# A change to a kernel

A Trainium2 kernel in raw Bass. Each change is traced through the code before it is run; then its result is given, and at the end why.

## The inputs

From the reference program:

~~~python
kernel_name = 'mk_vit_tower_cls_d1_tok_img256_r4_bac19c'
~~~

The reference program's inputs, by name, type and shape:

~~~text
x: float32 [8, 64, 128, 64]
cls_tok: float32 [1, 1, 64]
L0_tok_W: float32 [64, 1152]
L0_attn_WQ: float32 [64, 64]
L0_attn_WK: float32 [64, 64]
L0_attn_WV: float32 [64, 64]
L0_ffn_Wr: float32 [64, 8]
L0_ffn_br: float32 [8]
L0_ffn_W1: float32 [8, 64, 64]
L0_ffn_b1: float32 [8, 64]
L0_ffn_g1: float32 [8, 64]
L0_ffn_be1: float32 [8, 64]
L0_ffn_m1: float32 [8, 64]
L0_ffn_v1: float32 [8, 64]
L0_ffn_W2: float32 [8, 64, 64]
L0_ffn_b2: float32 [8, 64]
L0_ffn_g2: float32 [8, 64]
L0_ffn_be2: float32 [8, 64]
L0_ffn_m2: float32 [8, 64]
L0_ffn_v2: float32 [8, 64]
L0_ffn_Wo: float32 [8, 64, 64]
L0_ffn_bo: float32 [8, 64]
~~~

## The kernel

This version passes the check below. Parts that the changes do not touch are left out, as marked.

~~~python
from contextlib import ExitStack
import numpy as np
import concourse.bass as bass
from concourse import mybir
F32 = mybir.dt.float32
F32R = mybir.dt.float32r
ALU = mybir.AluOpType
ACT = mybir.ActivationFunctionType
AX = mybir.AxisListType.X
NB, C, T, V = 8, 64, 128, 64
D = 64
NTOK = 16
PATCH = 16
STEP = 8
S = V * NTOK
NT = S // 128
# ... lines 17 to 20 left out
NEXP, NPAIR = 8, 4
CH = 512
QG = 4
# ... lines 24 to 36 left out
def tower(nc, x, cls_tok, tok_W, WQ, WK, WV, Wr, br, W1, b1, g1, be1, m1, v1,
          W2, b2, g2, be2, m2, v2, Wo, bo, ident_in, dft_in, out):
    ctx = ExitStack()
    def sb(name, shape, dt=F32):
        return ctx.enter_context(nc.sbuf_tensor(name, shape, dt))
# ... lines 42 to 45 left out
    with ctx:
# ... lines 47 to 52 left out
        xc = sb("xc", [128, NT, D])
        sq = sb("sq", [128, NT, D])
        e32 = [sb(f"e32_{i}", [128, NT, D]) for i in range(2)]
# ... lines 56 to 60 left out
        facc = sb("facc", [128, 1, CH])
        eT = [sb(f"eT{i}", [128, CH]) for i in range(2)]
# ... lines 63 to 69 left out
        UT = sb("UT", [128, CH])
        U2 = [sb("U0", [128, CH]), UT]
# ... lines 72 to 74 left out
        E2T = sb("E2T", [128, NB, CH])
# ... lines 76 to 78 left out
        ident = sb("ident", [128, 128])
# ... lines 80 to 85 left out
        WVT = sb("WVT", [128, D])
# ... lines 87 to 99 left out
        WrB = sb("WrB", [128, 2 * NEXP])
# ... lines 101 to 112 left out
        st = sb("st", [128, 4, NT])
        st2 = sb("st2", [128, 4, NT])
        pz = sb("pz", [128, 5, QG])
        pzl = sb("pzl", [128, 5, QG])
# ... lines 117 to 122 stand in the diff
        h2c = sb("h2c", [8, D])
        ccx = sb("ccx", [8, D])
        e2c = sb("e2c", [8, D])
        e2cT = sb("e2cT", [64, 8])
        h1c = sb("h1c", [128, NPAIR, 8])
        t2c = sb("t2c", [64, NEXP, 8])
# ... lines 129 to 132 left out
        EPs = EP[:, :, :].rearrange("p a n -> p (a n)")
        Wraw = EPs[:, 2496:2496 + NF * C].rearrange("p (f c) -> p f c", c=C)
        turn = EPs[:, 0:2496].rearrange("p (a d) -> p a d", d=D)
        sumO = xc2[:, 0:5, :]
# ... lines 137 to 142 stand in the diff
              [EPs[:, CH * e:CH * e + CH] for e in range(NEXP)]]
        yT = [UT, Z[:, 0:CH]]
        Sp = [pb(f"Sp{i}", [128, 2 * CH]) for i in range(2)]
        PTB = pb("PTB", [128, 2 * CH])
        PTp = [PTB[:, CH * i:CH * i + CH] for i in range(2)]
        MM = pb("MM", [128, 2 * CH])
        M0, M1 = MM[:, 0:CH], MM[:, CH:2 * CH]
        L1p = [[Sp[i][:, CH * c:CH * c + CH] for c in range(2)] for i in range(2)]
# ... lines 151 to 153 left out
        ld_first, ld_w0, ld_w, ld_ffn, ld_bn, st_cls = (
            sem(n) for n in "ld_first ld_w0 ld_w ld_ffn ld_bn st_cls".split())
        ld_x = [sem(f"ld_x{q}") for q in range(2)]
        ld_xa = [sem(f"ld_xa{q}") for q in range(2)]
        eye2_done, turn_low, turn_high, turn_pad, wodd_ready, wevn_ready, odd_done = (
            sem(n) for n in "eye2_done turn_low turn_high turn_pad wodd_ready wevn_ready odd_done".split())
        y_ready, z_done, zt_ready, h_done = (
            sem(n) for n in "y_ready z_done zt_ready h_done".split())
        n1_sum, n1_mean, n1_cent, n1_sq, n1_ss, n1_var, n1_rstd = (
            sem(n) for n in "n1_sum n1_mean n1_cent n1_sq n1_ss n1_var n1_rstd".split())
        e_done, sr_ready, sr_done, r0_done = (
            sem(n) for n in "e_done sr_ready sr_done r0_done".split())
        et_ready, et_done, g_ready, g0_done, g1_done = (
            sem(n) for n in "et_ready et_done g_ready g0_done g1_done".split())
        s_ready, negm_done, exp_done, tri_done, p_done, pt_ready, pt_done = (
            sem(n) for n in "s_ready negm_done exp_done tri_done p_done pt_ready pt_done".split())
        u_ready, u_done, o_ready, p0_arg, p0_exp, p0_done, tot_done, rinv_done = (
            sem(n) for n in "u_ready u_done o_ready p0_arg p0_exp p0_done tot_done rinv_done".split())
        left_done = sem("left_done")
        a0_done, ot_done, pv_done, pvs_done, h2_done = (
            sem(n) for n in "a0_done ot_done pv_done pvs_done h2_done".split())
        n2_sum, n2_mean, n2_cent, n2_sq, n2_ss, n2_var, n2_rstd = (
            sem(n) for n in "n2_sum n2_mean n2_cent n2_sq n2_ss n2_var n2_rstd".split())
        e2_done, facc_done, e2t_ready, e2t_done = (
            sem(n) for n in "e2_done facc_done e2t_ready e2t_done".split())
        passed_pool, passed_dve, passed_pe = (
            sem(n) for n in "passed_pool passed_dve passed_pe".split())
        l1_ready, h1_done, l2_ready, t_done = (
            sem(n) for n in "l1_ready h1_done l2_ready t_done".split())
        l3_ready, y_done, ysum_done, tr_ready, o_done, hw_done = (
            sem(n) for n in "l3_ready y_done ysum_done tr_ready o_done hw_done".split())
        oc_done = sem("oc_done")
        st_out = [sem(f"st_out{i}") for i in range(2)]
        once = {
            "pool_steps": """const_set const_set const_set const_set ag_z gwp_z bo_z wr_z u0_z pick_made pick_made pick_made c_var c_rstd bn_var bn_m bn_rstd bn_scale bn_ms bn_shift
                bn_c2z bn_diag bn_w2
# ... lines 190 to 201 stand in the diff
        def nth(step, n):
            engine, = (steps for steps in once.values() if step in steps)
            return [0, *(place + 1 for place, name in enumerate(engine) if name == step)][max(n, 0)]
        def up_to_last(batches):
# ... lines 206 to 218 left out
        NCH = 12
# ... lines 220 to 227 left out
        def tile_of(p, down):
            return NT - 1 - p if down else p
        def chunks_at(p, down):
            if not down:
                return chunks(p)
            t = NT - 1 - p
# ... lines 234 to 240 stand in the diff
        @block.sync
        def _(sp):
            sp.dma_start(ident[:, :], ident_in).then_inc(ld_first, 16)
# ... lines 244 to 268 left out
            for s in range(2):
                sp.dma_start(Wof[64:128, 1 - s:NEXP:2, :], Wo.rearrange("(a s) h k -> s h a k", s=2)[s, :, :, :]).then_inc(ld_ffn, 16)
            sp.wait_ge(pool_steps, nth("wr_z", 1))
            for c in range(2):
                sp.dma_start(WrB[64 * c:64 * c + 64, NEXP * c:NEXP * c + NEXP], Wr).then_inc(ld_ffn, 16)
# ... lines 274 to 293 left out
        def _(pool):
# ... lines 295 to 370 left out
            def ln2_rstd(b):
                pool.wait_ge(n2_ss, at(b + 1))
                pool.sem_inc(passed_pool)
                pool.tensor_scalar(st2[:, 2, :], st2[:, 1, :], 1.0 / D, EPS_LN, ALU.mult, ALU.add).then_inc(n2_var, 1)
                pool.wait_ge(n2_var, at(b + 1))
                pool.sem_inc(passed_pool)
                pool.tensor_tensor(st2[:, 3, :], st2[:, 2, :], cst[:, 8:8 + NT], ALU.pow).then_inc(n2_rstd, 1)
            def feat_sum(b):
                pool.wait_ge(e2t_done, at(b + 1))
                pool.sem_inc(passed_pool)
                pool.wait_ge(facc_done, at(b + 1))
                pool.sem_inc(passed_pool)
                pool.tensor_tensor(facc[:, :, :], facc[:, :, :], E2T[:, bass.ds(b, 1), :], ALU.add).then_inc(facc_done, 1)
# ... lines 384 to 409 left out
            def last_batch(b):
                tri(b, 2, True)
                tri(b, 3, True)
                add_class(b - 1, 1)
# ... lines 414 to 425 stand in the diff
                pool.wait_ge(pv_done, 2 * b + order + 1)
                hb = Hb(b, QG * g, QG)
                pool.tensor_tensor(hb, hb, pv[:, :, :], ALU.add).then_inc(pvs_done, 1)
            def class_h():
                pool.wait_ge(dve_steps, nth("k_a0", 1))
                pool.tensor_tensor(ccx[:, :], v0B[0:8, :], clsS[:, 6:7].to_broadcast([8, D]), ALU.mult).then_inc(pool_steps, 1)
                pool.wait_ge(pool_steps, nth("k_h1", 1))
                pool.tensor_tensor(h2c[:, :], ccx[:, :], c0B[0:8, :], ALU.add).then_inc(pool_steps, 1)
            def class_rstd():
                pool.wait_ge(dve_steps, nth("k_ss", 1))
                pool.tensor_scalar(clsS[:, 10:11], clsS[:, 9:10], 1.0 / D, EPS_LN, ALU.mult, ALU.add).then_inc(pool_steps, 1)
                pool.wait_ge(pool_steps, nth("k_var", 1))
                pool.tensor_tensor(clsS[:, 11:12], clsS[:, 10:11], cst[0:8, 8:9], ALU.pow).then_inc(pool_steps, 1)
# ... lines 439 to 444 left out
            with pool.Fori(0, NB // 2 - 2) as j:
                pairs(2 * j + 1)
                pairs(2 * j + 2)
# ... lines 448 to 454 stand in the diff
                pool.wait_ge(pool_steps, nth("t_var" + name, 1))
                pool.tensor_tensor(st[:, 3, half], st[:, 2, half], cst[:, 8:8 + QG], ALU.pow).then_inc(pool_steps, 1)
            def resid(b, c):
                hb = Hb(b, QG * c, QG)
                pool.tensor_tensor(hb, hb, wob[:, QG * c:QG * c + QG, :], ALU.add).then_inc(hw_done, 1)
            pool.wait_ge(dve_steps, nth("c_m", 2))
            pool.wait_ge(dve_steps, nth("q_wc", 1))
            pool.tensor_tensor(t2c[:, :, :], t2c[:, :, :], bc(gw9[0:64, NT, :], 8), ALU.mult).then_inc(pool_steps, 1)
            pool.wait_ge(dve_steps, nth("q_wbc", 1))
            pool.tensor_tensor(h2c[:, :], h2c[:, :], wob[0:8, NT, :], ALU.add).then_inc(hw_done, 1)
# ... lines 465 to 468 left out
        def _(act):
            def copy(dst, src):
                return act.activation(dst, src, ACT.Copy)
# ... lines 472 to 474 left out
            act.dma_start(c0B[:, :], cls_tok[0, :, :].to_broadcast([128, D])).then_inc(ld_w, 16)
# ... lines 476 to 478 left out
            copy(sumO[:, 0:4, :], Sp[0][:, 0:4 * D].rearrange("p (r d) -> p r d", d=D)).then_inc(odd_done, 1)
            copy(sumO[64:128, 4, :], Sp[0][64:128, 4 * D:5 * D]).then_inc(odd_done, 1)
            act.wait_ge(dve_steps, nth("c_cent", 1))
            act.activation(e0B[:, :], c1B[:, :], ACT.Square).then_inc(act_steps, 1)
            act.wait_ge(pe_steps, nth("a_ready", 1))
            for i in range(2):
                copy(A32[:, i, :], M1[:, 0:D]).then_inc(act_steps, 1)
            copy(AT32[:, :], M1[0:64, D:2 * D]).then_inc(act_steps, 1)
            copy(WVT[:, :], M1[:, 2 * D:3 * D]).then_inc(act_steps, 1)
# ... lines 488 to 517 left out
            def expo(b, q, p, down=False):
                act.wait_ge(negm_done, at(8 * b + p + 1))
                act.wait_ge(p_done, at(8 * b + p - 1))
                t = tile_of(p, down)
                n = 128 * t
                act.activation(EP[:, p % 2, n:n + 128], W4[p % 4][:, n:n + 128], ACT.Exp, bias=negm[q][:, t:t + 1],
                               scale=-1.0).then_inc(exp_done, 1)
                if t > 0:
                    act.activation(EP[:, p % 2, 0:n], W4[p % 4][:, 0:n], ACT.Exp, bias=negm[q][:, t:t + 1],
                                   scale=-1.0).then_inc(left_done, 1)
            def pt_copy(b, p, down=False):
                t = tile_of(p, down)
                for i, k0, n in chunks_at(p, down):
                    act.wait_ge(pt_ready, at(NCH * b + i + 1))
                    g, tq = t // QG, t % QG
                    if t in ((QG - 1,) if down else (0, QG)):
                        act.wait_ge(u_ready, at(2 * (b - 1) + g + 1))
                    copy((PTd if down and g else PT[g])[:, k0:k0 + n, 128 * tq:128 * tq + 128],
                         PTp[i % 2][:, 0:128 * n].rearrange("p (k q) -> p k q", q=128)).then_inc(pt_done, 1)
# ... lines 537 to 548 left out
            def ln2_sq(b):
                act.wait_ge(n2_cent, at(b + 1))
                act.wait_ge(e2t_ready, at(b))
                act.activation(e232[:, :, :], xc2[:, :, :], ACT.Square).then_inc(n2_sq, 1)
            def e2t_copy(b, bank):
                act.wait_ge(e2t_ready, at(b + 1))
                copy(E2T[:, bass.ds(b, 1), :], bank[:, 0:CH].unsqueeze(1)).then_inc(e2t_done, 1)
            def h1_wide(n):
                b, p = n // NPAIR, n % NPAIR
                act.wait_ge(l1_ready, 2 * n + 2)
                if b > 3:
                    act.wait_ge(l2_ready, 8 * (b - 4) + 2 * p + 2)
                act.activation(h1[b % 4][:, :, p, :], l1_bank(n)[:, :].rearrange("p (c s) -> p c s", c=2), ACT.Relu,
                               bias=c1[:, p:p + 1], scale=s1[:, p:p + 1]).then_inc(h1_done, 2)
# ... lines 563 to 657 left out
            pairs(NB - 2, 0, y_next=False)
            b = NB - 1
            def last_sq(name, half):
                act.wait_ge(dve_steps, nth("t_cent" + name, 1))
# ... lines 662 to 669 stand in the diff
            pt_copy(b, 2, True)
            pt_copy(b, 3, True)
# ... lines 672 to 710 stand in the diff
            h1_wide(10)
            h1_wide(11)
            act.wait_ge(pe_steps, nth("q_wT", 1))
            copy(wT[:, 0:256], M0[:, 0:256]).then_inc(act_steps, 1)
            copy(wTc[:, :], M0[0:NEXP, 256:384]).then_inc(act_steps, 1)
            for i in range(NPAIR):
                act.wait_ge(pe_steps, nth("q_bc", i + 1))
                copy(WB[:, 2 * i:2 * i + 2, :], Sp[i % 2][:, :].rearrange("p (e s) -> p e s", e=2)).then_inc(act_steps, 1)
            def y_copy(b):
                act.wait_ge(l3_ready, at(4 * b + 4))
                act.wait_ge(tr_ready, at(b - 1))
                copy(yT[b % 2][:, :], Q0 if b == NB - 1 else M1).then_inc(y_done, 1)
# ... lines 723 to 728 stand in the diff
                    h1_wide(n)
            y_copy(NB - 1)
        @block.vector
        def _(dve):
            dve.wait_ge(ld_first, 32)
            dve.tensor_tensor(eye2[:, :], ident[:, 0:D], ident[:, D:2 * D], ALU.add).then_inc(eye2_done, 1)
# ... lines 735 to 739 left out
            dve.reduce_sum(st[:, 0, 0:1], c0B[:, :], AX).then_inc(dve_steps, 1)
            dve.wait_ge(dve_steps, nth("c_sum", 1))
            dve.tensor_scalar(st[:, 0, 0:1], st[:, 0, 0:1], -1.0 / D, None, ALU.mult).then_inc(dve_steps, 1)
            dve.wait_ge(dve_steps, nth("c_mean", 1))
            dve.tensor_scalar(c1B[:, :], c0B[:, :], st[:, 0, 0:1], None, ALU.add).then_inc(dve_steps, 1)
# ... lines 745 to 747 left out
            dve.tensor_tensor(Wef[:, 0:4, 0, :], sumE[:, 0:4, :], sumO[:, 0:4, :], ALU.add).then_inc(dve_steps, 1)
# ... lines 749 to 751 left out
            dve.reduce_sum(st[:, 1, 0:1], e0B[:, :], AX).then_inc(dve_steps, 1)
            dve.wait_ge(pool_steps, nth("c_rstd", 1))
            dve.tensor_scalar(e0B[:, :], c1B[:, :], st[:, 3, 0:1], None, ALU.mult).then_inc(dve_steps, 1)
            def ln1_centre(b):
                dve.wait_ge(h_done, at(b + 1))
                dve.sem_inc(passed_dve)
                dve.reduce_sum(st[:, 0, :], Hb(b), AX).then_inc(n1_sum, 1)
                dve.wait_ge(n1_sum, at(b + 1))
                dve.tensor_scalar(st[:, 0, :], st[:, 0, :], -1.0 / D, None, ALU.mult).then_inc(n1_mean, 1)
                dve.wait_ge(n1_mean, at(b + 1))
                dve.tensor_tensor(xc[:, :, :], Hb(b), bc(st[:, 0, :], D), ALU.add).then_inc(n1_cent, 1)
# ... lines 763 to 775 left out
            def smax(b, q, p, down=False):
                dve.wait_ge(s_ready, at(8 * b + p + 1))
                if p < 4:
                    dve.wait_ge(pt_ready, at(NCH * (b - 1) + 2 * p + 6))
                else:
                    dve.wait_ge(pt_ready, at(NCH * b + (2 * p - 6 if down else p - 3)))
                t = tile_of(p, down)
                dve.tensor_scalar(W4[p % 4], Sp[p % 2][:, :], -SCALE, sr[q][:, place(t), 0:1], ALU.mult, ALU.min,
                                  accum_out=negm[q][:, t:t + 1]).then_inc(negm_done, 1)
            def mask(b, q, p, down=False):
                dve.wait_ge(tri_done, at(8 * b + p + 1))
                t = tile_of(p, down)
                if t > 0:
                    dve.wait_ge(left_done, at(7 * b + p + (1 if down else 0)))
                n = 128 * (t + 1)
                dve.scalar_tensor_tensor(out=W4[p % 4][:, 0:n], in0=W4[p % 4][:, 0:n], scalar=0.0, in1=EP[:, p % 2, 0:n],
                                         op0=ALU.not_equal, op1=ALU.mult,
                                         accum_out=rsum[q][:, t:t + 1]).then_inc(p_done, 1)
            def class_arg(b, q, g, order=None, pz=pz):
                order = g if order is None else order
                ts = slice(QG * g, QG * g + QG)
                dve.wait_ge(negm_done, at(8 * b + 4 * order + 4))
                dve.scalar_tensor_tensor(out=pz[:, 0, :], in0=sr[q][:, g:NT:2, 0], scalar=-1.0, in1=negm[q][:, ts],
                                         op0=ALU.mult, op1=ALU.add).then_inc(p0_arg, 1)
# ... lines 800 to 819 left out
            def ln2_centre(b):
                dve.wait_ge(h2_done, at(2 * b + 2))
                dve.sem_inc(passed_dve)
                dve.reduce_sum(st2[:, 0, :], Hb(b), AX).then_inc(n2_sum, 1)
                dve.wait_ge(n2_sum, at(b + 1))
                dve.tensor_scalar(st2[:, 0, :], st2[:, 0, :], -1.0 / D, None, ALU.mult).then_inc(n2_mean, 1)
                dve.wait_ge(n2_mean, at(b + 1))
                dve.tensor_tensor(xc2[:, :, :], Hb(b), bc(st2[:, 0, :], D), ALU.add).then_inc(n2_cent, 1)
            def ln2_ss(b):
                dve.wait_ge(n2_sq, at(b + 1))
                dve.reduce_sum(st2[:, 1, :], e232[:, :, :], AX).then_inc(n2_ss, 1)
            def ln2_e(b):
                dve.wait_ge(n2_rstd, at(b + 1))
                dve.tensor_tensor(e2tok, xc2[:, :, :].rearrange("p (c i) d -> p c i d", c=2),
                                  st2[:, 3, :].rearrange("p (c i) -> p c i", c=2).unsqueeze(3).to_broadcast([128, 2, QG, D]),
                                  ALU.mult).then_inc(e2_done, 1)
# ... lines 836 to 840 left out
            def class_max():
                dve.wait_ge(pe_steps, nth("k_r0T", 1))
                dve.tensor_reduce(clsS[:, 0:1], M0[0:8, 0:128], AX, ALU.min).then_inc(dve_steps, 1)
                dve.wait_ge(dve_steps, nth("k_max", 1))
                dve.tensor_scalar(clsS[:, 1:2], w00[0:8, 0:1], -SCALE, clsS[:, 0:1], ALU.mult, ALU.min).then_inc(dve_steps, 1)
                dve.wait_ge(dve_steps, nth("k_max2", 1))
                dve.scalar_tensor_tensor(out=clsS[:, 2:3], in0=w00[0:8, 0:1], scalar=SCALE, in1=clsS[:, 1:2],
                                         op0=ALU.mult, op1=ALU.add).then_inc(dve_steps, 1)
# ... lines 849 to 865 left out
            def class_ss():
                dve.wait_ge(act_steps, nth("k_sq", 1))
                dve.reduce_sum(clsS[:, 9:10], e2c[:, :], AX).then_inc(dve_steps, 1)
# ... lines 869 to 941 left out
            def last_centre(name, half):
                dve.tensor_scalar(st[:, 0, half], st[:, 0, half], -1.0 / D, None, ALU.mult).then_inc(dve_steps, 1)
                dve.wait_ge(dve_steps, nth("t_mean" + name, 1))
                dve.tensor_tensor(xc[:, half, :], Hb(b, half.start, QG), bc(st[:, 0, half], D), ALU.add).then_inc(dve_steps, 1)
            def last_ss(name, half):
                dve.wait_ge(act_steps, nth("t_sq" + name, 1))
                dve.reduce_sum(st[:, 1, half], sq[:, half, :], AX).then_inc(dve_steps, 1)
            def last_add(t, pz_, o):
                dve.scalar_tensor_tensor(out=H[:, b, D * t:D * t + D], in0=o, scalar=pz_[:, 3, t % QG:t % QG + 1],
                                         in1=H[:, b, D * t:D * t + D], op0=ALU.mult, op1=ALU.add,
                                         accum_out=st[:, 0, t:t + 1]).then_inc(dve_steps, 1)
            def last_e(c, half):
                dve.wait_ge(pool_steps, nth("t_rstd" + "BA"[c], 1))
                return dve.tensor_tensor(eltok[:, c, :, :], xc[:, half, :], bc(st[:, 3, half], D), ALU.mult)
            A, B = slice(QG, NT), slice(0, QG)
            class_arg(b - 1, 0, 1)
            smax(b, 1, 2, True)
            smax(b, 1, 3, True)
            mask(b, 1, 2, True)
            p0_rest(b - 1, 0, 1)
# ... lines 962 to 1025 stand in the diff
                                  bc(negc2[0:64, s:NEXP:2], 8), ALU.max).then_inc(dve_steps, 1)
            dve.wait_ge(act_steps, nth("q_exp", 1))
            dve.reduce_sum(gs9[:, 1, :], gl9[:, :, :], AX).then_inc(dve_steps, 1)
            dve.wait_ge(dve_steps, nth("q_sum", 1))
            dve.reciprocal(gs9[:, 2, :], gs9[:, 1, :]).then_inc(dve_steps, 1)
            dve.wait_ge(dve_steps, nth("q_rc", 1))
            for r in range(2):
                dve.tensor_tensor(gwp[:, :, r, 0:2 * NEXP].rearrange("p i (c e) -> p i c e", c=2),
# ... lines 1034 to 1036 left out
            dve.tensor_tensor(gw9[:, NT:NT + 1, :], gl9[:, NT:NT + 1, :], bc(gs9[:, 2, NT:NT + 1], NEXP), ALU.mult).then_inc(dve_steps, 1)
# ... lines 1038 to 1046 left out
            def y_sum(b):
                dve.wait_ge(y_done, at(b + 1))
                dve.tensor_tensor(yT[b % 2][:, :], yP[b // (NB - 1)][0], yT[b % 2][:, :], ALU.add).then_inc(ysum_done, 1)
            def out_add(b):
# ... lines 1051 to 1053 left out
                dve.tensor_tensor(O32[b % 2][:, :, :].rearrange("p (c i) d -> p i c d", c=2),
                                  yP[b // (NB - 1)][0].rearrange("p (i c d) -> p i c d", c=2, d=D),
                                  Hb(b).rearrange("p (c i) d -> p i c d", c=2), ALU.add).then_inc(o_done, 1)
# ... lines 1057 to 1078 left out
        def _(pe):
            ON = dict(start=True, stop=True)
# ... lines 1081 to 1149 left out
            def g_pair(b, q, late=0):
                pe.wait_ge(et_done, at(b + 1))
                pe.wait_ge(pt_done, at(NCH * (b - 1) + 3 + 2 * late))
# ... lines 1153 to 1156 left out
            def sr_turn(b, q, late=0):
                pe.wait_ge(pt_done, at(NCH * (b - 1) + 4 + 2 * late))
# ... lines 1159 to 1161 left out
            def e_turn_early(b, q):
                pe.wait_ge(e_done, at(b + 1))
                pe.wait_ge(negm_done, at(8 * (b - 1) + 5))
# ... lines 1165 to 1167 left out
            def g_quarters(b, q):
                pe.wait_ge(et_done, at(b + 1))
                pe.wait_ge(pt_done, at(NCH * (b - 1) + 4))
                pe.sem_inc(passed_pe)
                for s in range(2):
                    for c in range(2):
                        rows = slice(64 * c, 64 * c + 64)
                        ins = pe.matmul(PTp[c][64 * s:64 * s + 64, :], A32[rows, s, :], eT[q][rows, :], **ON)
                ins.then_inc(g_ready, 1)
            def sr_early(b, q):
                pe.wait_ge(ot_done, at(2 * (b - 1)))
# ... lines 1179 to 1184 stand in the diff
                pe.wait_ge(negm_done, at(8 * b + p - 1))
                pe.sem_inc(passed_pe)
                for s in range(2):
                    for c in range(2):
                        rows = slice(64 * c, 64 * c + 64)
                        ins = pe.matmul(Sp[p % 2][64 * s:64 * s + 64, CH * c:CH * c + CH],
                                        G[q][rows, 128 * t + 64 * s:128 * t + 64 * s + 64], eT[q][rows, :], **ON)
                ins.then_inc(s_ready, 1)
            def p_turn(b, p, late=0, paired=False, down=False):
                for i, k0, n in chunks_at(p, down):
                    pe.wait_ge(p_done, at(8 * b + p + 1))
                    pe.wait_ge(pt_done, at(NCH * b + i - 1))
# ... lines 1197 to 1214 left out
            def u_last(tiles, bank, lo):
                products = [(k, max(lo, 128 * k)) for k in range(tiles)]
                for k, q0 in products:
                    top = D if k in (1, 2) else 0
                    ins = pe.matmul(bank[top:top + D, q0:max(lo + 128, CH if lo else 128)], e32[1][:, place(k), :],
                                    PT[0][:, k, q0:max(lo + 128, CH if lo else 128)], start=(k < 2), stop=(k >= tiles - 2),
                                    skip_group_check=True)
                ins.then_inc(pe_steps, 1)
# ... lines 1223 to 1250 left out
            def e2_turn(b, bank, paired=False, e2=e232):
                pe.wait_ge(e2_done, at(b + 1))
                if paired:
                    pe.wait_ge(negm_done, at(8 * (b + 2) + 1))
                for i in range(QG):
                    ins = pe.transpose(bank[:, 128 * i:128 * i + 128], e2[:, 2 * i:2 * i + 2, :], ident[:, :])
                ins.then_inc(e2t_ready, 1)
# ... lines 1258 to 1297 left out
            pe.matmul(Q0[:, 2 * D:3 * D], e0T[:, :], WVT[0:64, :], **ON).then_inc(pe_steps, 1)
# ... lines 1299 to 1314 left out
            def layer1(n, free=None):
                b, p = n // NPAIR, n % NPAIR
                pe.wait_ge(e2t_done, b + 1)
                if n < NMID:
                    pe.wait_ge(pt_done, free)
                else:
                    pe.wait_ge(h1_done, 2 * n - 2)
# ... lines 1322 to 1328 stand in the diff
                        ins = pe.matmul(l1_bank(n)[64 * s:64 * s + 64, CH * c:CH * c + CH],
                                        W1f[rows, 128 * p + 64 * s:128 * p + 64 * s + 64], E2T[rows, b, :], **ON)
                ins.then_inc(l1_ready, 2)
            def first_batch():
                for t in range(NT):
                    if t < NT - 2:
                        score(0, 0, t + 2)
# ... lines 1336 to 1354 left out
            def pairs(b, q, y_next=True, y_more=True):
# ... lines 1356 to 1363 left out
                else:
                    layer1(0, NCH * b + 2)
                score(b, q, 4)
                score(b, q, 5)
                if not y_next:
                    pe.wait_ge(h1_done, 2)
                p_turn(b, 2, paired=True)
# ... lines 1371 to 1376 stand in the diff
                g_quarters(b + 1, 1 - q)
                score(b, q, 6)
                score(b, q, 7)
                p_turn(b, 4, paired=True)
                sr_early(b + 1, 1 - q)
                p_turn(b, 5, paired=True)
                if y_next:
# ... lines 1384 to 1393 left out
                else:
                    pe.wait_ge(h1_done, 4)
# ... lines 1396 to 1398 left out
                if not y_next:
                    pe.wait_ge(dve_steps, nth("bn_bo", 2))
# ... lines 1401 to 1406 left out
                if y_next:
                    pe.wait_ge(e2t_done, at(b))
# ... lines 1409 to 1436 left out
            def layer3(b, j):
# ... lines 1438 to 1442 left out
                elif j == 0:
                    pe.wait_ge(h1_done, 8 * NB)
# ... lines 1445 to 1465 left out
            def weight_rows(i):
                if i < 2:
                    pe.wait_ge(h1_done, 22 + 2 * i)
                else:
                    pe.wait_ge(act_steps, nth("q_bcc", i - 1))
                for r in range(2):
                    rows = slice(64 * r, 64 * r + 64)
                    ins = pe.matmul(L1p[i % 2][r], pick[rows, i, :, :], wT[rows, :], **ON)
                ins.then_inc(pe_steps, 1)
# ... lines 1475 to 1480 stand in the diff
            score(b, 1, 4, True)
            score(b, 1, 5, True)
# ... lines 1483 to 1495 stand in the diff
                top = D if k % 4 in (1, 2) else 0
                ins = pe.matmul(M1[top:top + D, q0:CH], e32[1][:, place(k), :], PTd[:, k, q0:CH],
                                start=(k < 2), stop=(k >= NT - 2), skip_group_check=True)
            ins.then_inc(u_ready, 1)
            pe.wait_ge(h1_done, 8)
            p_turn(b, 4, paired=True, down=True)
            p_turn(b, 5, paired=True, down=True)
            pe.wait_ge(u_done, 3 * b + 1)
# ... lines 1504 to 1550 stand in the diff
                for s in range(2):
                    rows = slice(64 * s, 64 * s + 64)
                    ins = pe.matmul(PTp[s][0:64, 8 * p:8 * p + 8], W2f[rows, p, :], h1c[rows, p, :], **ON)
            ins.then_inc(pe_steps, 1)
            layer1(10)
            layer1(11)
            layer2(0, 0)
            pe.wait_ge(dve_steps, nth("q_w", 2))
            for i in range(QG):
                pe.transpose((M0, M1)[i // 2][:, 128 * (i % 2):128 * (i % 2) + 128], gwp[:, i, :, :], ident[:, :])
            pe.wait_ge(dve_steps, nth("q_wc", 1))
            pe.transpose(M0[0:NEXP, 256:384], gw9[:, NT, :], ident[:, :]).then_inc(pe_steps, 1)
            pe.wait_ge(act_steps, nth("q_wTa", 1))
            pe.wait_ge(dve_steps, nth("q_wTd", 1))
            weight_rows(0)
            pe.wait_ge(act_steps, nth("q_wTc", 1))
            for i in range(QG):
                pe.matmul(M0[:, 128 * i:128 * i + 128], wT[0:64, 128 * i:128 * i + 128], bo2[:, :, :], **ON)
            pe.matmul(M1[:, 0:D], wTc[:, :], bo2[0:NEXP, 0, :], **ON).then_inc(pe_steps, 1)
# ... lines 1570 to 1576 left out
            for e in range(NEXP):
                ins = pe.matmul(M1[0:64, 128:136], Wof[0:64, e, :], t2c[:, e, :], start=(e == 0), stop=(e == NEXP - 1),
                                skip_group_check=True)
            ins.then_inc(pe_steps, 1)
            layer2(0, 3)
            pe.wait_ge(act_steps, nth("c_y", 1))
            pe.transpose(M1[0:8, 192:192 + D], yTc[:, :], ident[0:64, 0:64]).then_inc(pe_steps, 1)
# ... lines 1584 to 1592 stand in the diff
                    layer1(n)
                layer2(b, 2)
                turn_out(b - 1)
                for n in L1_AT[b][1]:
                    layer1(n)
# ... lines 1598 to 1627 left out
~~~

## The check

Each version is built for the chip and then run in the instruction-level simulator with its race detector on. The run must end, and the outputs must be finite and agree with the reference within bounds. A version can fail by a data race, a semaphore race, a deadlock, NaN or inf, wrong values, a read of memory that it has not written, or a refusal by the build. The simulator fills memory that was never written with NaN and refuses most reads of bytes that still belong to an earlier tile. The race detector takes semaphore waits and drains, with what follows from them, as order. Queue order serves between TensorE's matmuls and transposes, except in the row-tile case below; on another engine it does not order a compute instruction's write after an earlier compute instruction's read, whatever the distance. It also counts as data races, when nothing orders them, two engines on one PSUM bank and 32-partition quadrant, reads included; two matmuls from different row tiles of one tiling mode into one bank and quadrant; and two Pool instructions in which different Q7 cores both read or both write the same 16 partitions, the cores being counted from each operand's start partition. A wait on an engine's compute instruction covers its earlier compute instructions. Most reads of SBUF or PSUM bytes last written under another tensor's name are refused, padding included.

## Change 1, to the kernel above

~~~diff
--- before.py
+++ after.py
@@ -117,6 +117,7 @@
         cst = sb("cst", [128, 16])
         gl9 = sb("gl9", [128, 9, NEXP])
         gw9 = sb("gw9", [128, 9, NEXP])
+        glx = sb("glx", [128, NT * NEXP])
         gs9 = sb("gs9", [128, 3, 9])
         f64 = sb("f64", [64, 128])
         clsS = sb("clsS", [8, 16])
@@ -137,6 +138,7 @@
         wT = EPs[:, 0:CH]
         wTc = EPs[0:NEXP, CH:CH + 128]
         e2tok = e232[:, :, :].rearrange("p (i c) d -> p c i d", c=2)
+        XT = eT[1]
         eltok = e32[0][:, :, :].rearrange("p (i c) d -> p c i d", c=2)
         O32 = [xc, xc2]
         t2 = [[(G[e // 2] if e < 4 else SN[:, (e - 4) // 2, :])[:, CH * (e % 2):CH * (e % 2) + CH] for e in range(NEXP)],
@@ -190,12 +192,12 @@
                 k_h1 k_h2 k_var k_rstd t_varA t_rstdA t_varB t_rstdB c_t""".split(),
             "act_steps": """c_sq a_copied a_copied a_copied a_copied bn_Tc c_e0Tc
                 bn_row bn_neg bn_neg bn_neg bn_neg bn_c2 bn_c2 c_ag c_ag c_vecc c_vecc
-                k_exp t_uac t_ubc k_sq t_sqA t_sqB k_eTc q_cmc q_exp q_wTa q_wTc q_bcc q_bcc q_bcc q_bcc c_y""".split(),
+                k_exp k_sq t_uac t_ubc t_sqA q_cmc q_cmc q_x7c t_sqB q_x7c q_exp q_wTa q_wTc q_bcc q_bcc q_bcc q_bcc c_y""".split(),
             "dve_steps": """c_sum c_mean c_cent wef_done wef_done wef_done c_ss c_e0 c_w00p c_w00
-                bn_bo bn_bo k_max k_max2 k_neg k_p0 k_tot k_rc k_a0 k_sum k_mean k_cent
-                t_hA t_hA t_hA t_hA t_meanA t_centA t_hB t_hB t_hB t_ssA t_hB t_meanB t_centB k_ss t_ssB k_e2 t_e c_hs c_ha c_h1
-                q_lga q_lgb q_mx q_sub c_m c_m q_sum q_rc q_w q_w q_wc q_wTd q_wbc""".split(),
-            "pe_steps": """a_ready bn_T c_e0T bn_rows c_vec q_bo k_r0T t_ua t_ub t_oa t_ob k_eT c_l1 q_lf q_lg c_l2
+                bn_bo bn_bo k_max k_max2 k_neg k_p0 k_tot k_rc k_a0 k_sum k_mean k_cent k_ss
+                t_hA t_hA t_hA t_hA t_meanA t_centA k_e2 t_hB t_hB t_hB t_hB t_ssA t_meanB t_centB
+                t_ssB c_hs c_ha c_h1 q_lga q_x q_add q_mx q_sub t_e c_m c_m q_sum q_rc q_w q_w q_wc q_wTd q_wbc""".split(),
+            "pe_steps": """a_ready bn_T c_e0T bn_rows c_vec q_bo k_r0T t_ua t_ub t_oa t_ob k_eT q_x7 c_l1 q_x7 q_lc q_lg c_l2
                 q_wT q_bc q_wb q_bc q_bc q_bc c_l3 c_tr""".split(),
         }
         pool_steps, act_steps, dve_steps, pe_steps = (sem(engine) for engine in once)
@@ -234,7 +236,7 @@
             if t >= QG:
                 return [(2 * p, 0, QG), (2 * p + 1, QG, t - QG + 1)]
             return [(QG + p, 0, t + 1)]
-        NMID = 5
+        NMID = 4
         def l1_bank(n):
             return PTB if n < NMID else Sp[n % 2]
         block = ctx.enter_context(nc.Block())
@@ -414,12 +416,13 @@
                 tri(b, 4, True)
                 add_tokens(b - 1, 1)
                 tri(b, 5, True)
-                add_up(b, 1, pz, 0)
                 tri(b, 6, True)
                 tri(b, 7, True)
-                ln2_rstd(b - 1)
+                add_up(b, 1, pz, 0)
                 class_h()
                 add_up(b, 0, pzl, 1)
+                class_rstd()
+                ln2_rstd(b - 1)
             def add_up(b, g, pz_, order):
                 pool.wait_ge(a0_done, 2 * b + order + 1)
                 pool.tensor_tensor(pv[:, :, :], bc(pz_[:, 4, :], D), bct(v0B[:, :], QG), ALU.mult).then_inc(pv_done, 1)
@@ -448,7 +451,6 @@
             pairs(NB - 3)
             pairs(NB - 2, down=True)
             last_batch(NB - 1)
-            class_rstd()
             for name, half in (("A", slice(QG, NT)), ("B", slice(0, QG))):
                 pool.wait_ge(dve_steps, nth("t_ss" + name, 1))
                 pool.tensor_scalar(st[:, 2, half], st[:, 1, half], 1.0 / D, EPS_LN, ALU.mult, ALU.add).then_inc(pool_steps, 1)
@@ -662,8 +664,8 @@
                 act.activation(sq[:, half, :], xc[:, half, :], ACT.Square).then_inc(act_steps, 1)
             class_exp(b - 1, 1)
             pt_copy(b, 0, True)
+            expo(b, 1, 2, True)
             pt_copy(b, 1, True)
-            expo(b, 1, 2, True)
             expo(b, 1, 3, True)
             u_copy(b - 1, 1)
             h1_wide(2)
@@ -672,39 +674,42 @@
             expo(b, 1, 4, True)
             expo(b, 1, 5, True)
             class_exp(b, 0)
+            expo(b, 1, 6, True)
             h1_wide(3)
-            ln2_sq(b - 1)
+            expo(b, 1, 7, True)
+            act.wait_ge(dve_steps, nth("k_neg", 1))
+            act.activation(clsS[:, 3:4], clsS[:, 2:3], ACT.Exp).then_inc(act_steps, 1)
             act.wait_ge(u_ready, 2 * b + 1)
             act.wait_ge(o_ready, 2 * b)
             copy(UT[:, :], M1[:, :]).then_inc(u_done, 1)
             pt_copy(b, 4, True)
-            expo(b, 1, 6, True)
             pt_copy(b, 5, True)
-            expo(b, 1, 7, True)
-            act.wait_ge(dve_steps, nth("k_neg", 1))
-            act.activation(clsS[:, 3:4], clsS[:, 2:3], ACT.Exp).then_inc(act_steps, 1)
             act.wait_ge(p0_arg, 2 * b + 2)
             act.activation(pzl[:, 1, :], pzl[:, 0, :], ACT.Exp).then_inc(p0_exp, 1)
+            pt_copy(b, 6, True)
+            pt_copy(b, 7, True)
             h1_wide(4)
-            pt_copy(b, 6, True)
+            act.wait_ge(dve_steps, nth("k_cent", 1))
+            act.activation(e2c[:, :], ccx[:, :], ACT.Square).then_inc(act_steps, 1)
             act.wait_ge(pe_steps, nth("t_ua", 1))
             copy(U2[0][:, 128:CH], M0[:, 128:CH]).then_inc(act_steps, 1)
-            pt_copy(b, 7, True)
             act.wait_ge(pe_steps, nth("t_ub", 1))
-            copy(U2[0][0:64, 0:128], Sp[0][0:64, 0:128]).then_inc(act_steps, 1)
+            copy(U2[0][0:64, 0:128], PTp[0][0:64, 0:128]).then_inc(act_steps, 1)
+            ln2_sq(b - 1)
             h1_wide(5)
-            act.wait_ge(dve_steps, nth("k_cent", 1))
-            act.activation(e2c[:, :], ccx[:, :], ACT.Square).then_inc(act_steps, 1)
             last_sq("A", slice(QG, NT))
-            e2t_copy(b - 1, M1)
-            last_sq("B", slice(0, QG))
-            h1_wide(6)
             act.wait_ge(pe_steps, nth("k_eT", 1))
             copy(e2cT[:, :], PTp[0][0:64, 128:136]).then_inc(act_steps, 1)
             copy(f64[:, :], PTp[0][0:64, 144:272]).then_inc(act_steps, 1)
+            h1_wide(6)
+            act.wait_ge(pe_steps, nth("q_x7", 1))
+            copy(XT[:, 2 * 128:CH], M1[:, 2 * 128:CH]).then_inc(act_steps, 1)
+            last_sq("B", slice(0, QG))
+            act.wait_ge(pe_steps, nth("q_x7", 2))
+            copy(XT[:, 0:2 * 128], M1[:, 0:2 * 128]).then_inc(act_steps, 1)
+            e2t_copy(b - 1, M0)
             h1_wide(7)
             h1_wide(8)
-            e2t_copy(b, M1)
             h1_wide(9)
             act.wait_ge(dve_steps, nth("q_sub", 1))
             act.activation(gl9[:, :, :], gl9[:, :, :], ACT.Exp).then_inc(act_steps, 1)
@@ -723,6 +728,7 @@
             act.wait_ge(pe_steps, nth("c_l3", 1))
             copy(yTc[:, :], M1[0:64, 128:136]).then_inc(act_steps, 1)
             h1_wide(12)
+            e2t_copy(NB - 1, Sp[1])
             for b in range(1, NB):
                 y_copy(b - 1)
                 for n in (*L1_AT[b][0], *L1_AT[b][1]):
@@ -962,64 +968,69 @@
             mask(b, 1, 3, True)
             smax(b, 1, 4, True)
             smax(b, 1, 5, True)
+            class_arg(b, 1, 1, 0)
+            smax(b, 1, 6, True)
             o_norm(b - 1, 1)
-            class_arg(b, 1, 1, 0)
             mask(b, 1, 4, True)
-            ln2_centre(b - 1)
+            smax(b, 1, 7, True)
+            class_max()
             mask(b, 1, 5, True)
-            class_max()
-            smax(b, 1, 6, True)
+            class_arg(b, 1, 0, 1, pzl)
+            mask(b, 1, 6, True)
             p0_rest(b, 1, 1, 0)
-            smax(b, 1, 7, True)
-            class_arg(b, 1, 0, 1, pzl)
-            ln2_ss(b - 1)
-            mask(b, 1, 6, True)
             class_weight()
             mask(b, 1, 7, True)
             p0_rest(b, 1, 0, 1, pzl)
             class_centre()
+            ln2_centre(b - 1)
+            class_ss()
             dve.wait_ge(pvs_done, 2 * b + 1)
             dve.wait_ge(o_ready, 2 * b + 1)
             for t in range(QG, NT):
                 last_add(t, pz, M1[:, D * (t - QG):D * (t - QG) + D])
             dve.wait_ge(dve_steps, nth("t_hA", QG))
             last_centre("A", A)
-            ln2_e(b - 1)
+            ln2_ss(b - 1)
+            dve.wait_ge(pool_steps, nth("k_rstd", 1))
+            dve.tensor_scalar(e2c[:, :], ccx[:, :], clsS[:, 11:12], None, ALU.mult).then_inc(dve_steps, 1)
             dve.wait_ge(pvs_done, 2 * b + 2)
             dve.wait_ge(pe_steps, nth("t_oa", 1))
             for t in range(1, QG):
                 last_add(t, pzl, M0[:, D * t:D * t + D])
+            dve.wait_ge(pe_steps, nth("t_ob", 1))
+            last_add(0, pzl, PTp[1][:, 0:D])
             last_ss("A", A)
-            dve.wait_ge(pe_steps, nth("t_ob", 1))
-            last_add(0, pzl, Sp[0][:, CH:CH + D])
             dve.wait_ge(dve_steps, nth("t_hB", QG))
             last_centre("B", B)
-            class_ss()
+            ln2_e(b - 1)
             last_ss("B", B)
-            dve.wait_ge(pool_steps, nth("k_rstd", 1))
-            dve.tensor_scalar(e2c[:, :], ccx[:, :], clsS[:, 11:12], None, ALU.mult).then_inc(dve_steps, 1)
-            dve.wait_ge(e2t_done, NB - 1)
-            dve.wait_ge(facc_done, NB - 1)
-            dve.tensor_tensor(facc[:, 0, :], facc[:, 0, :], E2T[:, b - 1, :], ALU.add).then_inc(facc_done, 1)
-            last_e(1, A).then_inc(dve_steps, 1)
             dve.wait_ge(pe_steps, nth("c_l1", 1))
             dve.tensor_tensor(h1c[:, :, :], PTp[1][:, 352:384].rearrange("p (a n) -> p a n", n=8), bc(s1, 8), ALU.mult).then_inc(dve_steps, 1)
             dve.wait_ge(dve_steps, nth("c_hs", 1))
             dve.tensor_tensor(h1c[:, :, :], h1c[:, :, :], bc(c1, 8), ALU.add).then_inc(dve_steps, 1)
             dve.wait_ge(dve_steps, nth("c_ha", 1))
             dve.tensor_scalar(h1c[:, :, :], h1c[:, :, :], 0.0, None, ALU.max).then_inc(dve_steps, 1)
-            last_e(0, B).then_inc(e2_done, 1)
-            dve.wait_ge(pe_steps, nth("q_lf", 1))
-            dve.scalar_tensor_tensor(out=gl9[:, :, :], in0=M0[:, 0:72].rearrange("p (t e) -> p t e", e=NEXP), scalar=1.0 / NB,
+            dve.wait_ge(e2t_done, NB - 1)
+            dve.wait_ge(facc_done, NB - 1)
+            dve.tensor_tensor(facc[:, 0, :], facc[:, 0, :], E2T[:, b - 1, :], ALU.add).then_inc(facc_done, 1)
+            dve.wait_ge(pe_steps, nth("q_lc", 1))
+            dve.scalar_tensor_tensor(out=gl9[:, :, :], in0=PTp[0][:, 0:72].rearrange("p (t e) -> p t e", e=NEXP), scalar=1.0 / NB,
                                      in1=bct(brB[:, :], 9), op0=ALU.mult, op1=ALU.add).then_inc(dve_steps, 1)
+            dve.wait_ge(pool_steps, nth("t_rstdB", 1))
             dve.wait_ge(pe_steps, nth("q_lg", 1))
-            dve.wait_ge(dve_steps, nth("q_lga", 1))
-            dve.scalar_tensor_tensor(out=gl9[:, 0:NT, :], in0=M0[:, 0:64].rearrange("p (t e) -> p t e", e=NEXP),
+            dve.tensor_tensor(glx[:, :].rearrange("p (i c e) -> p i c e", i=QG, c=2),
+                              M1[:, 0:64].rearrange("p (c i e) -> p i c e", i=QG, c=2),
+                              st[:, 3, :].rearrange("p (c i) -> p i c", c=2).unsqueeze(3).to_broadcast([128, QG, 2, NEXP]),
+                              ALU.mult).then_inc(dve_steps, 1)
+            dve.wait_ge(dve_steps, nth("q_x", 1))
+            dve.scalar_tensor_tensor(out=gl9[:, 0:NT, :], in0=glx[:, :].rearrange("p (t e) -> p t e", e=NEXP),
                                      scalar=1.0 / NB, in1=gl9[:, 0:NT, :], op0=ALU.mult, op1=ALU.add).then_inc(dve_steps, 1)
-            dve.wait_ge(dve_steps, nth("q_lgb", 1))
+            dve.wait_ge(dve_steps, nth("q_add", 1))
             dve.reduce_max(gs9[:, 0, :], gl9[:, :, :], AX).then_inc(dve_steps, 1)
             dve.wait_ge(dve_steps, nth("q_mx", 1))
             dve.tensor_tensor(gl9[:, :, :], gl9[:, :, :], bc(gs9[:, 0, :], NEXP), ALU.subtract).then_inc(dve_steps, 1)
+            last_e(1, A).then_inc(dve_steps, 1)
+            last_e(0, B).then_inc(e2_done, 1)
             dve.wait_ge(pe_steps, nth("c_l2", 1))
             for s in range(2):
                 dve.tensor_tensor(t2c[:, s:NEXP:2, :], (PTp[s][0:64, 0:32]).rearrange("p (a n) -> p a n", n=8),
@@ -1179,6 +1190,8 @@
                 for i in range(QG):
                     ins = pe.matmul(M1[:, 4 * i:4 * i + 4], eT[q][:, 128 * i:128 * i + 128], agT[:, :], **ON)
                 ins.then_inc(sr_ready, 1)
+            def keep_up(bank, n):
+                pe.matmul(bank[:, 0:n], ident[:, :], E2T[:, 0, 0:n], **ON)
             def score(b, q, p, down=False):
                 t = tile_of(p, down)
                 pe.wait_ge(g0_done if t < QG else g1_done, at(b + 1))
@@ -1322,7 +1335,7 @@
                 if n == 12:
                     pe.wait_ge(act_steps, nth("q_bcc", 3))
                 if n == 13:
-                    pe.wait_ge(act_steps, nth("q_bcc", 4))
+                    pe.wait_ge(e2t_done, NB)
                 for s in range(2):
                     for c in range(2):
                         rows = slice(64 * c, 64 * c + 64)
@@ -1371,6 +1384,9 @@
                 p_turn(b, 3, paired=True)
                 o_group(b - 1, 1)
                 e_turn_early(b + 1, 1 - q)
+                if not y_next:
+                    pe.wait_ge(pt_done, NCH * b + 4)
+                    keep_up(PTp[0], 256)
                 if y_next:
                     y_piece(b + 2, q, 4)
                     y_piece(b + 2, q, 5)
@@ -1475,6 +1491,8 @@
             score(b, 1, 2, True)
             score(b, 1, 3, True)
             p_turn(b, 0, paired=True, down=True)
+            pe.wait_ge(e2t_done, b - 1)
+            keep_up(M0, CH)
             p_turn(b, 1, paired=True, down=True)
             u_group(b - 1, 0, 1, paired=True)
             layer1(2, NCH * b + 4)
@@ -1483,13 +1501,13 @@
             pe.wait_ge(h1_done, 6)
             p_turn(b, 2, paired=True, down=True)
             p_turn(b, 3, paired=True, down=True)
+            score(b, 1, 6, True)
             pe.wait_ge(r0_done, NB)
             pe.wait_ge(e2t_done, b - 1)
             pe.transpose(M0[0:8, 0:128], r0min[:, :], ident[:, :]).then_inc(pe_steps, 1)
             o_group(b - 1, 1)
+            score(b, 1, 7, True)
             layer1(3, NCH * b + 8)
-            score(b, 1, 6, True)
-            score(b, 1, 7, True)
             pe.wait_ge(ot_done, 2 * b)
             for k in range(NT):
                 q0 = 128 * max(0, k - QG)
@@ -1504,47 +1522,57 @@
             for i in range(QG):
                 ins = pe.matmul(M1[:, D * i:D * i + D], UT[:, 128 * i:128 * i + 128], WVT[:, :], **ON)
             ins.then_inc(o_ready, 1)
-            layer1(4, NCH * b + 10)
-            pe.wait_ge(h1_done, 10)
+            pe.wait_ge(negm_done, 8 * NB - 1)
+            layer1(4)
             p_turn(b, 6, paired=True, down=True)
-            pe.wait_ge(negm_done, 8 * NB)
-            layer1(5)
+            p_turn(b, 7, paired=True, down=True)
             pe.wait_ge(pt_done, NCH * b + 11)
             pe.wait_ge(dve_steps, nth("k_max", 1))
             u_last(QG, M0, 128)
-            p_turn(b, 7, paired=True, down=True)
             pe.wait_ge(pt_done, NCH * NB)
-            u_last(1, Sp[0], 0)
+            u_last(1, PTp[0], 0)
+            pe.wait_ge(negm_done, 8 * NB)
+            layer1(5)
             pe.wait_ge(act_steps, nth("t_uac", 1))
             for i in range(1, QG):
                 ins = pe.matmul(M0[:, D * i:D * i + D], U2[0][:, 128 * i:128 * i + 128], WVT[:, :], **ON)
             ins.then_inc(pe_steps, 1)
             pe.wait_ge(act_steps, nth("t_ubc", 1))
-            pe.matmul(Sp[0][:, CH:CH + D], U2[0][:, 0:128], WVT[:, :], **ON).then_inc(pe_steps, 1)
+            pe.matmul(PTp[1][:, 0:D], U2[0][:, 0:128], WVT[:, :], **ON).then_inc(pe_steps, 1)
+            def x_turn(x, bank, first, last):
+                for i in range(first, last):
+                    ins = pe.transpose(bank[:, 128 * i:128 * i + 128], x[:, 2 * i:2 * i + 2, :], ident[:, :])
+                ins.then_inc(pe_steps, 1)
+            layer1(6)
             pe.wait_ge(dve_steps, nth("t_hA", QG))
-            e2_turn(b - 1, M1)
-            pe.wait_ge(dve_steps, nth("t_hB", QG))
-            layer1(6)
+            keep_up(M1, CH)
             pe.wait_ge(dve_steps, nth("k_e2", 1))
             pe.transpose(PTp[0][0:64, 128:136], e2c[:, :], ident[0:8, 0:8])
             pe.matmul(PTp[0][0:64, 144:272], e2c[:, :], onesf[0:8, 0:128], **ON).then_inc(pe_steps, 1)
             layer1(7)
+            pe.wait_ge(dve_steps, nth("t_hA", QG))
+            x_turn(xc, M1, 2, QG)
             pe.wait_ge(act_steps, nth("q_cmc", 1))
+            pe.wait_ge(dve_steps, nth("t_hB", QG))
             for p in range(NPAIR):
                 ins = pe.matmul(PTp[1][:, 352 + 8 * p:360 + 8 * p], W1f[0:64, 128 * p:128 * p + 128], e2cT[:, :], **ON)
             ins.then_inc(pe_steps, 1)
+            pe.wait_ge(dve_steps, nth("t_centB", 1))
+            pe.wait_ge(act_steps, nth("q_x7c", 1))
+            x_turn(xc, M1, 0, 2)
+            keep_up(M0, 256)
+            e2_turn(b - 1, M0)
             layer1(8)
+            keep_up(PTp[0], 384)
             pe.wait_ge(facc_done, NB)
             for i in range(QG):
-                pe.matmul(M0[:, 16 * i:16 * i + 16], facc[:, 0, 128 * i:128 * i + 128], WrB[:, :], **ON)
-            pe.matmul(M0[:, 64:72], f64[:, :], WrB[0:64, 0:NEXP], **ON).then_inc(pe_steps, 1)
-            e2_turn(b, M1, e2=e32[0])
+                pe.matmul(PTp[0][:, 16 * i:16 * i + 16], facc[:, 0, 128 * i:128 * i + 128], WrB[:, :], **ON)
+            pe.matmul(PTp[0][:, 64:72], f64[:, :], WrB[0:64, 0:NEXP], **ON).then_inc(pe_steps, 1)
+            pe.wait_ge(act_steps, nth("q_x7c", 2))
+            for i in range(QG):
+                ins = pe.matmul(M1[:, 16 * i:16 * i + 16], XT[:, 128 * i:128 * i + 128], WrB[:, :], **ON)
+            ins.then_inc(pe_steps, 1)
             layer1(9)
-            pe.wait_ge(e2t_done, NB)
-            pe.wait_ge(dve_steps, nth("q_lga", 1))
-            for i in range(QG):
-                ins = pe.matmul(M0[:, 16 * i:16 * i + 16], E2T[:, b, 128 * i:128 * i + 128], WrB[:, :], **ON)
-            ins.then_inc(pe_steps, 1)
             pe.wait_ge(pool_steps, nth("bn_w2", 1))
             pe.wait_ge(dve_steps, nth("c_h1", 1))
             for p in range(NPAIR):
@@ -1584,9 +1612,17 @@
             layer1(12)
             layer3(0, 0)
             layer3(0, 1)
+            def last_turn():
+                pe.wait_ge(act_steps, nth("q_bcc", 4))
+                pe.wait_ge(e2_done, NB)
+                for i in range(QG):
+                    ins = pe.transpose(L1p[1][0][:, 128 * i:128 * i + 128], e32[0][:, 2 * i:2 * i + 2, :], ident[:, :])
+                ins.then_inc(e2t_ready, 1)
             for b in range(1, NB):
                 layer2(b, 0)
                 layer3(b - 1, 2)
+                if b == 1:
+                    last_turn()
                 layer3(b - 1, 3)
                 layer2(b, 1)
                 for n in L1_AT[b][0]:
~~~

### Trace

1. Hunks, in order.
- New SBUF `glx` [128,64]. `XT` is another handle on `eT[1]`. The step lists are reordered; new names are `q_x7c`, `q_x7`, `q_lc`, `q_x`, `q_add`. `NMID` goes from 5 to 4.
- Pool: `last_batch` reordered, `class_rstd` moved inside it.
- ACT: last-batch `expo`, `pt_copy`, `h1_wide`, `ln2_sq` moved. The second U copy now reads `PTp[0]`. Two `XT` copies come from M1. `e2t_copy(b-1)` reads M0, and the last `e2t_copy` reads `Sp[1]`.
- DVE: last batch reordered. The facc logits are read from `PTp[0]`, the last-batch logits from M1 with an rstd multiply into `glx`. `last_e` moves later.
- PE: `keep_up` dummy matmuls into M0, M1 and `PTp[0]`; scores 6 and 7 earlier; `layer1(4)` in `Sp[0]`; `u_last(1)` in `PTp[0]`, its product in `PTp[1]`; `x_turn`; facc logits in `PTp[0]`; XT logits in M1; `last_turn` into `Sp[1]`; `layer1(13)` waits on `e2t_done`.

2. Do the step lists match issue order?
- ACT issues k_exp, e2c Square (k_sq), the two U copies, sqA, e2cT and f64 (q_cmc twice), XT, sqB, XT, q_exp. This matches.
- DVE issues k_cent, k_ss, four t_hA, meanA, centA, k_e2, four t_hB, ssA, meanB, centB, ssB, c_hs, c_ha, c_h1, q_lga, q_x, q_add, q_mx, q_sub, t_e, c_m. This matches.
- PE issues k_r0T, t_ua, t_ub, t_oa, t_ob, k_eT, q_x7, c_l1, q_x7, q_lc, q_lg, c_l2. This matches.
- Pool issues k_h1, k_h2, k_var, k_rstd. This matches. Every `nth` value names the intended instruction.

3. Is `Sp[0]` free for `layer1(4)`? With b=7, `pe.wait_ge(negm_done, 8 * NB - 1)` is 63, which is smax p=6, the last reader of `Sp[0]`. Its internal wait is `h1_done` 6. `layer1(5)` in `Sp[1]` waits 64 and `h1_done` 8. `layer1(6)` waits 10, which covers `h1_wide(4)`. The banks are free.

4. `layer1(3, NCH*b+8)` takes PTB after chunks 0 to 7 are copied; chunk 8 follows `pe.wait_ge(h1_done, 8)`. smax(6) needs `pt_ready` NCH*b+6, and PE has issued p_turn 2 and 3 before score 6. No cycle appears there.

5. Could the reordered tail deadlock? Pool runs add_up(1), class_h, add_up(0), class_rstd, ln2_rstd. `class_rstd` needs k_ss, which needs ACT k_sq, which needs k_cent, which class_h precedes. `ln2_rstd` needs ln2_ss, reached after centA, which needs only add_up(1) and `o_ready` 15. ACT reaches `ln2_sq` after the U copies, which need nothing from ln2. The chain runs forward.

6. The U path. `u_last(QG, M0, 128)` needs tiles 1 to 3, chunks 8 to 10, and waits count NCH*b+11; k_max releases M0. `u_last(1, PTp[0], 0)` waits all 96 chunk copies. Its ACT reader completes at t_ubc, which PE awaits before writing `PTp[1]` and, later, `PTp[0][0:64, 128:136]`. DVE's read of `PTp[1][:, 0:D]` is the fourth t_hB, awaited before the c_l1 matmuls. Ordered.

7. Does `x_turn(xc, M1, 2, QG)` see centred data? Its printed wait is t_hA, which is too early. PE already waited k_e2, however, which follows t_centA on DVE, so that closes it. The second half waits t_centB. `keep_up(M1, CH)` waits t_hA 4, the last DVE read of M1. `XT` overwrites `eT[1]` after the scores that used it, since the copy waits q_x7 on PE.

8. Layout of the new logits. `XT` block i holds tiles 2i and 2i+1, so M1 column 8t+e is tile t. `"p (c i e) -> p i c e"` reads tile 4c+i into slot 2i+c of `glx`, the slot order that `eltok` gives. `st` is read as `(c i)`, the same. At i=1, c=1 the value is tile 5, slot 3, on all three operands. There is one PSUM input, the output is SBUF, and `t_rstdB` covers both halves. Values hold, and `glx` is fully written before q_add reads it.

9. `last_turn` writes `Sp[1]` after q_bcc 4 and `e2_done` 8; ACT copies it, and `layer1(13)` waits `e2t_done` 8. `e2_turn(b-1, M0)` comes after t_hB, so the DVE reads of M0 are finished. Both are ordered. `keep_up(PTp[0], 256)` waits for four chunk copies, ordered too.

10. `PTp[0]` once more, after `layer1(8)`. `keep_up(PTp[0], 384)` overwrites columns 0 to 383. The f64 copy (q_cmc 2) lies before q_x7c 1 on ACT, which PE awaited. Then PE writes logits to `PTp[0][:, 0:72]` and raises q_lc. DVE reads them: `pe.wait_ge` has no part in this, only `dve.wait_ge(pe_steps, nth("q_lc", 1))`, then `in0=PTp[0][:, 0:72]`, which raises q_lga.

11. What writes `PTp[0]` next? Is it held for q_lga? PE continues with q_x7c 2, XT logits in M1, `layer1(9)`, then `pe.wait_ge(pool_steps, nth("bn_w2", 1))`, `pe.wait_ge(dve_steps, nth("c_h1", 1))`, then `pe.matmul(PTp[s][0:64, 8 * p:8 * p + 8], ...)`. For s=0 that is partitions 0 to 63, columns 0 to 31 of the same bank. c_h1 precedes q_lga on DVE, so that wait does not cover the read. The removed block held `pe.wait_ge(dve_steps, nth("q_lga", 1))`, and it was needed for M0 then.

12. Does another chain cover it? `facc_done` 8 comes from the DVE add before q_lga. `layer1(9)` waits `e2t_done` 3 and `h1_done` 16, that is `h1_wide(7)`; ACT before it waits PE and earlier DVE and Pool steps, none after q_lga (q_exp comes later, after `h1_wide(9)`). bn_w2 is an early Pool step. q_x7c 2 needs no DVE step after t_centB. Nothing orders DVE's read before PE's write: same bytes for partitions 0 to 63, and the same bank and quadrants 0 and 1. The Trainium skill's PSUM page says two engines on one bank and quadrant at once is a collision, reads included. `layer1(9)` gives time but no order.

13. Forecast: no certain hang or build refusal was found, and the layout arithmetic is right. The c_l2 matmuls into `PTp[0]` are unordered with the q_lga read, on every schedule as the detector counts order. A data race on PSUM should be reported first.

Verdict before the run: it fails with a data race (chance of passing: 4 in 100).

### Result

The version failed with a data race.

~~~text
PsumBankConflict: PSUM bank conflict (core 0): DVE READ(PTB) and the earlier PE WRITE(PTB) both use PSUM bank 4, partitions 0-31, and nothing orders them: the earlier instruction is PE instruction #1157 and engine DVE is only synchronized with PE instructions through #1148.
Prior Instruction I-4223 :  PE Matmult wait:S[dve_steps]>=41 out=[dt.float32@PTB_set:[[1024, 64], [1, 8]]] in=[dt.float32@h1c_set:[[32, 64], [1, 8]], dt.float32@W2f_set:[[256, 64], [1, 64]]] start_tensor_calc=True stop_tensor_calc=True tile_size=(64, 64) tile_position=(0, 0) 
Current Instruction I-2428 : DVE TensorScalarPtr wait:S[pe_steps]>=16 out=[dt.float32@gl9_set:[[72, 128], [1, 72]]] in=[dt.float32@PTB_set:[[1024, 128], [1, 72]], 0.125, dt.float32@brB_set:[[8, 128], [0, 9], [1, 8]]] op0=AluOpType.mult reverse0=False op1=AluOpType.add reverse1=False apply_transpose=False is_tensor_scalar_addr=False is_scalar_tensor_tensor=True is_tensor_tensor_scan=False negate_second_output=False  update:S[dve_steps]++1
~~~

## Trying a fix

Steps 10 to 12 found it. PE #1157 is the c_l2 matmul into `PTp[0][0:64, 0:8]`; its wait, `dve_steps` 41, is c_h1. The DVE read, waiting `pe_steps` 16 (q_lc), raises 42, q_lga. PE must wait for 42 before writing PSUM bank 4 again.

~~~diff
--- before.py
+++ after.py
@@ -1575,5 +1575,5 @@
             layer1(9)
             pe.wait_ge(pool_steps, nth("bn_w2", 1))
-            pe.wait_ge(dve_steps, nth("c_h1", 1))
+            pe.wait_ge(dve_steps, nth("q_lga", 1))
             for p in range(NPAIR):
                 for s in range(2):
~~~

Count 42 completes the PTB read before the c_l2 matmuls and still covers c_h1 at 41, so `h1c` is ready. DVE needs only q_lc, which PE has issued, plus sums that PE already awaited through `facc_done`, so no cycle arises. The remaining risk is a later fault the first one hid: the q_x read of M1 against left-out `layer2` code, or the waits around `last_turn`. The step counts themselves do not move. Chance of passing: 82 in 100.

The patched version passed the check.

The run confirms that waiting for `q_lga` removes the conflict, and that the feared second fault around `last_turn` or M1 does not show in the check; the patched version was not run on a chip. The patch cures the fault. It gives up the overlap of the c_l2 matmuls, and of the PE work behind them, with the logits read. The `last_turn` hunk, which no run tested alone, is not proven by itself. No other printed place needs the same mend.

## Why change 1 failed

The deciding rule is in the message and on the Trainium skill's PSUM page: two engines on one bank and quadrant need an order. Before the change the logits lay in M0, and PE waited for their reader before rewriting that bank, ahead of these matmuls. That page gives collisions with wrong reads on a chip, and here the logits can also be overwritten, so a chip could compute wrong routing logits (not run).

The trace in hindsight. Steps 11 and 12 decided it, and they hold.

Step 5 is false in "centA, which needs only add_up(1) and `o_ready` 15": on the DVE queue `class_ss` stands before it and waits for ACT's `k_sq`, and the `t_hA` wait precedes it too. The chain still runs forward.

The passing patched version settles the doubts on deadlock, the slot layout, `last_turn` and the M1 and `Sp[0]` reuse, as far as the check goes. Step 7 rests partly on score code outside the changed lines.

To carry over. When a result moves to another PSUM bank and the block holding the wait for its reader is deleted, check that the next writer of the new bank is ordered after that reader, by a wait for the reader's own step or for something that follows it. A wait for an earlier step of the same engine does not cover the read.
